# A change to a kernel

A Trainium2 kernel in raw Bass. Each change is traced through the code before it is run; then its result is given, and at the end why.

## The inputs

From the reference program:

~~~python
kernel_name = 'mk_conv_preact_d1_conv_nchw512_4d1f68'
_drawn_inputs = setup_inputs
def setup_inputs(seed: int = 0):
    np.random.seed(seed)
    _w = jnp.asarray
    def _rec_inputs():
        import jax
        import jax.numpy as jnp
        _gk = jax.random.key(seed)
        x = 7.22e-05 + 1 * jax.random.normal(jax.random.fold_in(_gk, 1), (16, 512, 32, 32), jnp.float32)
        return x
    x = _rec_inputs()
    def _L0_conv_setup():
        import jax, jax.numpy as jnp
        import numpy as np
        NUM_HEADS = 8
        HEAD_SIZE = 64
        N_EMBED = 512
        key = jax.random.key(seed)
        ks = jax.random.split(key, 6)
        B, C, H, W = (16, N_EMBED, 32, 32)
        x = jax.random.normal(ks[0], (B, C, H, W), dtype=jnp.float32)
        s = 1.0 / np.sqrt(N_EMBED)
        Wq = jax.random.normal(ks[1], (NUM_HEADS, N_EMBED, HEAD_SIZE), dtype=jnp.float32) * s
        Wk = jax.random.normal(ks[2], (NUM_HEADS, N_EMBED, HEAD_SIZE), dtype=jnp.float32) * s
        Wv = jax.random.normal(ks[3], (NUM_HEADS, N_EMBED, HEAD_SIZE), dtype=jnp.float32) * s
        Wproj = jax.random.normal(ks[4], (NUM_HEADS * HEAD_SIZE, N_EMBED), dtype=jnp.float32) * s
        bproj = jax.random.normal(ks[5], (N_EMBED,), dtype=jnp.float32) * 0.01
        return {'x': x, 'Wq': Wq, 'Wk': Wk, 'Wv': Wv, 'Wproj': Wproj, 'bproj': bproj}
    _L0_conv_all = _L0_conv_setup()
    _L0_conv_in = {k: v for k, v in _L0_conv_all.items() if k in ('Wq', 'Wk', 'Wv', 'Wproj', 'bproj', )}
    del _L0_conv_all
    return {
        "x": x,
        "L0_conv_Wq": _L0_conv_in["Wq"],
        "L0_conv_Wk": _L0_conv_in["Wk"],
        "L0_conv_Wv": _L0_conv_in["Wv"],
        "L0_conv_Wproj": _L0_conv_in["Wproj"],
        "L0_conv_bproj": _L0_conv_in["bproj"],
    }
def setup_inputs(seed=0):
    import zlib
    import numpy as np
    out = dict(_drawn_inputs(seed))
    spreads = {}
    factors = {'L0_conv_bproj': 5.544}
    for name, (base, spread) in spreads.items():
        noise = np.random.default_rng([zlib.crc32(name.encode()), seed]).standard_normal(out[name].shape)
        drawn = base * np.exp(spread * noise) if base else spread * noise
        out[name] = jnp.asarray(drawn.astype(out[name].dtype))
    for name, factor in factors.items():
        out[name] = (out[name] * factor).astype(out[name].dtype)
    return out
~~~

## The kernel

This version passes the check below. Parts that the changes do not touch are left out, as marked.

~~~python
from contextlib import ExitStack
import concourse.bass as bass
from concourse import mybir
F32 = mybir.dt.float32
F32R = mybir.dt.float32r
ALU = mybir.AluOpType
ACT = mybir.ActivationFunctionType
AX = mybir.AxisListType
P = 128
GROUPS = 32
# ... lines 11 to 17 stand in the diff
WORK = {
    "plain": ((1, "mt", 1, 0, 1), (10, "mt", 0, 0, 1), (10, "qn", 0, 0, 3), (12, "qn", 1, 0, 3),
        (12, "qn", 0, 3, 4), (13, "qn", 1, 3, 4)),
    "values": ((1, "mt", 1, 0, 1), (3, "v", 0, 0, 4), (6, "v", 1, 0, 4), (10, "mt", 0, 0, 1),
# ... lines 22 to 30 left out
    "proj": ((1, "mt", 1, 0, 1), (3, "proj", 0, 0, 4), (4, "proj", 1, 0, 4), (5, "proj", 2, 0, 4),
        (6, "proj", 3, 0, 4), (8, "proj", 4, 0, 4), (9, "mt", 0, 0, 1), (10, "proj", 5, 0, 4),
        (11, "proj", 6, 0, 4), (12, "qn", 0, 0, 4), (13, "qn", 1, 0, 4), (14, "proj", 7, 0, 4)),
}
MAXIMA = {
# ... lines 36 to 40 left out
    "proj": (0, 1, 1, 1, 2, 0, 1, 2, 1, 2, 1, 1, 1, 1, 1, 0),
}
STAT_SLOTS = ((1, 2, 3, 3), (5, 6, 7, 8))
MEAN_SLOTS = (5, 8)
NORM_SLOTS = ((12, 12, 14, 15), (13, 13, 14, 15))
DEN_SLOTS = (9, 1)
# ... lines 47 to 52 stand in the diff
    "norm": ((0, 8), (), ()),
    "tokens": ((0, 8), (15,), (8,)),
    "next": ((0, 8), (), (6, 13, 14)),
    "proj": ((0, 8), (), ()),
}
def step_kind(h, has_next, proj):
    if proj:
        return "proj"
# ... lines 61 to 65 left out
def fillers(h, has_next, proj):
    slots = [[] for _ in range(BLOCKS)]
    for slot, kind, a, lo, hi in WORK[step_kind(h, has_next, proj)]:
# ... lines 69 to 72 left out
        slots[slot].append((kind, a, lo, hi))
    return slots
def max_blocks(h, has_next, proj):
    if h == 7 and not has_next:
# ... lines 77 to 82 stand in the diff
        self.prologue += [("mean", 1), ("var", 1)] + [("xt", t) for t in range(4, 8)]
        self.prologue += [("qk", 0), ("qk", 1), ("qn", 0), ("qn", 1), ("v", 0), ("v", 1), ("mt", 0), ("v", 2), ("v", 3)]
        self.place = {("start", 0, e): n for n, e in enumerate(self.prologue)}
        n = len(self.prologue)
        self.steps = {}
        for section, ks in (("first", [0]), ("body", range(1, 9)), ("last", range(1, 8))):
            if section == "last":
                n = body_start + self.per_batch * (batches - 1)
            if section == "body":
                body_start = n
            for k in ks:
                has_next = section != "last"
                slots = fillers(k % 8, has_next, k == 8)
                assert not slots[BLOCKS - 1]
# ... lines 97 to 105 left out
                for s in slots:
                    for kind, a, lo, hi in s:
                        if lo == 0:
                            self.place[section, k, (kind, a)] = n
                            n += 1
            if section == "body":
                self.per_batch = n - body_start
        for t in range(8):
            self.place["last", 8, ("proj", t)] = n + t
        assert self.per_batch % 2 == 0
class Step:
    def __init__(self, eng, it, section, k, plan, last_batch, bases):
        self.eng, self.it, self.section, self.k = eng, it, section, k
        self.plan, self.bases = plan, bases
        self.h = k % 8
        self.has_next = section != "last"
# ... lines 122 to 127 stand in the diff
        if per_batch not in self.bases:
            self.bases[per_batch] = self.eng.snap(self.it * per_batch)
        return self.bases[per_batch] + const
    def heads(self, per_head, ahead=0, more=0):
        return self.at(8 * per_head, per_head * (self.k + ahead) + more)
    def batches(self, per_batch, more):
        return self.at(per_batch, more)
    def bank(self, kind, arg, back=0):
        n = self.plan.place[self.section, self.k - back, (kind, arg)]
        per = self.plan.per_batch
        if self.looped:
            return n % 2, self.at(per // 2, n // 2)
        return n % 2, n // 2
    def done(self, slot):
        pieces = self.slots[slot - 1] if slot else []
        return [(kind, a) for kind, a, lo, hi in pieces if hi == CHUNKS[kind]]
def attention_block(nc, x, Wq, Wk, Wv, Wproj, bproj, out):
    B, C, H_, W_ = x.shape
    T = H_ * W_
    NH, _, D = Wq.shape
    CH = C // P
    TT = T // P
# ... lines 150 to 152 left out
    assert (C, T, NH, D, CH, TT, TC) == (512, 1024, 8, 64, 4, 8, 2)
    plan = Plan(B)
    xv = x.rearrange("b c h w -> b (c h w)").rearrange("b (k p c) -> b p k c", p=P, c=C)
    ov = out.rearrange("b c h w -> b (c h w)").rearrange("b (k p c) -> b p k c", p=P, c=C)
    inv_dram = nc.dram_tensor("inv_dram", (1, 512), F32).ap()
    with ExitStack() as ctx:
        def sb(name, shape, dt=F32):
            return ctx.enter_context(nc.sbuf_tensor(name, shape, dt))
        def sem(name):
            return ctx.enter_context(nc.semaphore(name))
        wqk_h = sb("wqk_h", [P, CH, NH, P], F32R)
# ... lines 164 to 170 stand in the diff
        xh = sb("xh", [P, CH, T], F32R)
        xl = sb("xl", [P, CH, T], F32R)
        VW = 2 * D + 1
        vh = sb("vh", [P, TT, NH // 2, VW], F32R)
        vl = sb("vl", [P, TT, NH // 2, VW], F32R)
        q_hh = sb("q_hh", [P, 2, T], F32R)
        q_lm = sb("q_lm", [P, 2, T], F32R)
        k_hl = sb("k_hl", [P, 2, T], F32R)
        k_h1 = sb("k_h1", [P, 2, T], F32R)
        prob = sb("prob", [P, 2, 512])
        prob_h = sb("prob_h", [P, 3, 512], F32R)
        prob_l = sb("prob_l", [P, 3, 512], F32R)
        acc = sb("acc", [P, 2, 512])
        inv_b = sb("inv_b", [P, 512])
# ... lines 185 to 192 stand in the diff
        bn = sb("bn", [P, 4, 6])
        mv = sb("mv", [P, 4, 2])
        gmean = sb("gmean", [P, 4])
        dev = sb("dev", [P, 4])
        dev2 = sb("dev2", [P, 4])
        spread = sb("spread", [P, 4])
        gvar = sb("gvar", [P, 4])
        rstd = sb("rstd", [P, 4])
        minus_half = sb("minus_half", [P, 4])
        ps = [ctx.enter_context(nc.psum_tensor(f"bank{n}", [P, 512], F32)) for n in range(8)]
        weights_in = sem("weights_in")
        wv_in = sem("wv_in")
        wp_in = sem("wp_in")
        bias_in = sem("bias_in")
        x_in = [sem(f"x_in{t}") for t in range(4)]
        res_in = [sem(f"res_in{n}") for n in range(RES)]
        y_out = [sem(f"y_out{n}") for n in range(RES)]
        den_in = sem("den_in")
        inv_out = sem("inv_out")
        inv_in = sem("inv_in")
        mrow_in = [sem("mrow_in0"), sem("mrow_in1")]
        w_hi = sem("w_hi")
        w_lo = sem("w_lo")
# ... lines 216 to 222 left out
        xt_done = sem("xt_done")
# ... lines 224 to 226 left out
        proj_done = sem("proj_done")
# ... lines 228 to 230 left out
        qk_twice = [[sem(f"qk_twice{slot}{a}") for a in range(2)] for slot in range(2)]
# ... lines 232 to 238 left out
        prob_l_ready = sem("prob_l_ready")
        prob_l_pool = sem("prob_l_pool")
        pv_done = sem("pv_done")
# ... lines 242 to 247 stand in the diff
        def lo_wait(eng, s, i):
            ahead, i = divmod(i, BLOCKS)
            if i in POOL_BLOCKS:
                eng.wait_ge(prob_l_pool, s.heads(per_pool, ahead, POOL_BLOCKS.index(i) + 1))
            else:
                n = sum(j not in POOL_BLOCKS for j in range(i + 1))
                eng.wait_ge(prob_l_ready, s.heads(per_dve, ahead, n))
        def entry_taken(eng, s, kind, a, back=0):
            bank, before = s.bank(kind, a, back)
            eng.wait_ge(taken[bank], before + 1)
        def start_taken(eng, kind, a):
            n = plan.place["start", 0, (kind, a)]
            eng.wait_ge(taken[n % 2], n // 2 + 1)
# ... lines 261 to 266 stand in the diff
            step(Step(eng, 0, "first", 0, plan, B, None))
            with eng.Fori(0, B - 1) as it:
                bases = {}
                for k in range(1, 9):
                    step(Step(eng, it, "body", k, plan, B, bases))
            for k in range(1, 8):
                step(Step(eng, B - 1, "last", k, plan, B, None))
        def ring3(s, i):
            return (BLOCKS * s.h + i) % (BLOCKS * NH) % 3
        def early(s, i):
            return int(s.h == 7 and i + AHEAD - BLOCKS in (0, 1))
        block = ctx.enter_context(nc.Block())
        @block.sync
        def _(sp):
            raw_qk = o[:, :, :].rearrange("p a t -> p (a t)").rearrange("p (c h m) -> p c h m", c=CH, h=NH)
            for t in range(4):
                sp.dma_start(xs[:, t, :], xv[0, :, t, :]).then_inc(x_in[t], 16)
            for r in range(RES):
                sp.sem_inc(y_out[r], 16)
            for c in range(CH):
                for half, w in ((0, Wq), (1, Wk)):
                    sp.dma_start(raw_qk[:, c, :, half * D:(half + 1) * D],
                                 w[:, c * P:(c + 1) * P, :].rearrange("h p d -> p h d")).then_inc(weights_in, 16)
            for t in range(4):
# ... lines 291 to 301 stand in the diff
            def twice(a, slot, count):
                sp.wait_ge(qk_hi, count)
                cols = slice(a * 512, (a + 1) * 512)
                sp.dma_start(q_hh[D:P, slot, cols].bitcast(F32),
                             q_hh[0:D, slot, cols].bitcast(F32)).then_inc(qk_twice[slot][a], 16)
                sp.dma_start(k_hl[0:D, slot, cols].bitcast(F32),
                             k_h1[0:D, slot, cols].bitcast(F32)).then_inc(qk_twice[slot][a], 16)
# ... lines 309 to 312 left out
            start_taken(sp, "mt", 0)
            max_row(0, 0)
            def den_to_square(s, ahead, tc):
                sp.wait_ge(acc_ready, s.heads(2, ahead, tc + 1))
                r = rows(s.h + ahead)[1]
                sp.dma_start(den[:, :], acc[r:r + 1, tc, :]).then_inc(den_in, 16)
            def inv_to_rows(s, ahead, tc):
                sp.wait_ge(inv_ready, s.heads(2, ahead, tc + 1))
                sp.dma_start(inv_dram[0:1, :].rearrange("a (p f) -> (a p) f", p=32), inv[:, :]).then_inc(inv_out, 16)
                sp.wait_ge(inv_out, s.heads(32, ahead, 16 * (tc + 1)))
# ... lines 323 to 328 stand in the diff
                entry_taken(sp, s, "proj", t)
                sp.dma_start(ov[b, :, t, :], res[:, t % RES, :]).then_inc(y_out[t % RES], 16)
            def step(s):
                first = s.section == "first"
                for i in range(BLOCKS):
                    if i == DEN_SLOTS[1] and not first:
                        den_to_square(s, -1, 1)
                    for kind, a in s.done(i):
                        if kind == "qk":
                            twice(a, (s.k + 1) % 2, s.heads(2, 1, a + 1))
                        if kind == "mt":
                            entry_taken(sp, s, "mt", a)
# ... lines 341 to 354 stand in the diff
                        if kind == "xt" and a < 4:
                            sp.wait_ge(xt_done, s.batches(8, 8 + a + 1))
                            sp.dma_start(xs[:, a, :], xv[s.it + 1, :, 4 + a, :]).then_inc(x_in[a], 16)
                    if s.section == "body" and s.k == 8:
                        if i < RES:
                            residual(s, i, s.it)
                        for t, at in enumerate(PROJ_SLOTS):
                            if i == at + 1:
                                store(s, t, s.it)
                                if 1 <= t <= TT - RES:
                                    residual(s, t + RES - 1, s.it)
            run(sp, step)
            s = Step(sp, B - 1, "last", 8, plan, B, None)
# ... lines 368 to 375 left out
            for t in range(TT - RES, TT):
                sp.wait_ge(y_out[t % RES], tile_count(s, t))
        @block.tensor
        def _(pe):
            def split_product(bank, cols, pairs, start, stop):
                n = len(pairs)
                for j, (w, m) in enumerate(pairs):
                    last = nc.tensor.matmul(ps[bank][:, cols], w, m, start=start and j == 0,
                                            stop=stop and j == n - 1)
                return last
            def entry(kind, a, lo, hi, bank, before, head, wait):
                w = ps[WB + bank]
                if lo == 0 and before is not None:
                    pe.wait_ge(taken[bank], before)
                wait()
                if kind in ("qk", "qn"):
                    cols = slice(a * 512, (a + 1) * 512)
                    for c in range(lo, hi):
                        last = split_product(WB + bank, slice(0, 512),
                                             [(wqk_h[:, c, head, :], xh[:, c, cols]),
                                              (wqk_l[:, c, head, :], xh[:, c, cols]),
                                              (wqk_h[:, c, head, :], xl[:, c, cols])], c == 0, c == CH - 1)
                    if hi == CH:
                        last.then_inc(qk_done, 1)
                elif kind == "v":
                    half, e = divmod(a, 4)
                    vcols = slice(half * 256, (half + 1) * 256)
                    for j in range(2):
                        t = slice((2 * e + j) * P, (2 * e + j + 1) * P)
                        for c in range(CH):
                            last = split_product(WB + bank, slice(j * 256, (j + 1) * 256),
                                                 [(xh[:, c, t], wv_h[:, c, vcols]),
                                                  (xh[:, c, t], wv_l[:, c, vcols]),
                                                  (xl[:, c, t], wv_h[:, c, vcols])], c == 0, c == CH - 1)
                    last.then_inc(v_done, 1)
                elif kind == "xt":
                    for c in range(CH):
                        last = nc.tensor.transpose(w[:, c * P:(c + 1) * P], xs[:, a % 4, c * P:(c + 1) * P],
                                                   ident[:, :])
                    last.then_inc(xt_done, 1)
                elif kind == "mean":
                    nc.tensor.matmul(w[:, 0:4], group_avg[:, :], mv[:, :, 0], start=True, stop=True).then_inc(mean_done, 1)
                elif kind == "var":
                    nc.tensor.matmul(w[:, 0:4], group_avg[:, :], spread[:, :], start=True, stop=True).then_inc(var_done, 1)
                elif kind == "mt":
# ... lines 421 to 428 stand in the diff
                keys, queries = slice(t * P, (t + 1) * P), slice(tc * 512, (tc + 1) * 512)
                wait()
                s_bank = ps[ST + n_bank]
                nc.tensor.matmul(s_bank[:, :], k_hl[:, slot, keys], q_hh[:, slot, queries], start=True, stop=False)
                nc.tensor.matmul(s_bank[:, :], k_h1[0:D + 1, slot, keys], q_lm[0:D + 1, slot, queries],
                                 start=False, stop=True).then_inc(scores_ready, 1)
            def row_scores(slot, j):
                t, half = divmod(j, 2)
                nc.tensor.matmul(ps[SM + j % 2][:, :], q_hh[:, slot, t * P:(t + 1) * P],
                                 k_hl[:, slot, half * 512:(half + 1) * 512], start=True, stop=True).then_inc(rows_ready, 1)
            nothing = lambda: None
            n = 0
            def start_entry(kind, a, h=0, wait=nothing):
                pos = plan.place["start", 0, (kind, a)]
                before = pos // 2 if pos >= 2 else None
                entry(kind, a, 0, 4 if kind in ("qk", "qn", "v", "xt") else 1, pos % 2, before, h, wait)
# ... lines 445 to 450 left out
            pe.wait_ge(w_hi, 1)
            pe.wait_ge(w_lo, 1)
# ... lines 453 to 458 left out
            pe.wait_ge(w_hi, 2)
            pe.wait_ge(w_lo, 2)
# ... lines 461 to 465 left out
            for j in range(BLOCKS):
# ... lines 467 to 471 left out
            start_entry("v", 2)
            start_entry("v", 3)
            scores(0, 0, 0, lambda: pe.wait_ge(mrow_in[0], 16))
# ... lines 475 to 481 stand in the diff
                    def wait():
                        if kind == "xt":
                            pe.wait_ge(xn_ready, s.batches(8, 8 + a + 1))
                        if kind == "mean":
                            pe.wait_ge(stat_done, s.batches(22, 22 + 11 * a + 8))
                        if kind == "var":
# ... lines 488 to 495 stand in the diff
                    if j == 0:
                        pe.wait_ge(k_split, s.heads(2, 1, 2))
                        for a in range(2):
                            pe.wait_ge(qk_twice[(s.k + 1) % 2][a], s.at(16 * NH, 32 * ((s.k + 1) // 2 + 1)))
                    pe.wait_ge(rows_used, s.heads(BLOCKS, 1, j - 1))
                    row_scores((s.k + 1) % 2, j)
            def step(s):
                first = s.section == "first"
                end = s.h == 7 and not s.has_next
                for i in range(BLOCKS):
                    ahead, j = divmod(i + AHEAD, BLOCKS)
                    if not (end and ahead):
                        def wait():
                            pe.wait_ge(prob_h_ready, s.heads(BLOCKS, 0, i + 1 + early(s, i)))
                            if j == 0:
                                pe.wait_ge(mrow_in[0], s.heads(16, 1, 16))
                            if j == TT:
                                pe.wait_ge(mrow_in[1], s.heads(16, 0, 16))
                        scores((s.k + ahead) % 2, j, ring3(s, i + AHEAD), wait)
# ... lines 515 to 518 left out
                    if t == 0 and not (first and tc == 0):
                        pe.wait_ge(acc_ready, s.heads(2, 0, tc))
# ... lines 521 to 531 left out
                    bank = PVB
                    nc.tensor.matmul(ps[bank][:, :], v_hi_op, prob_h[:, ring, :], start=t == 0, stop=False)
                    nc.tensor.matmul(ps[bank][:, :], v_lo_op, prob_h[:, ring, :], start=False, stop=False)
                    nc.tensor.matmul(ps[bank][:, :], v_hi_op, prob_l[:, ring, :],
                                     start=False, stop=t == TT - 1).then_inc(pv_done, 1)
                    if i not in s.first[0]:
# ... lines 538 to 547 stand in the diff
            def exp_to(out, bank):
                return nc.scalar.activation(out, ps[ST + bank][:, :], ACT.Exp, scale=SCALE)
            def take(kind, a, bank, slot, count):
                w = ps[WB + bank]
                if kind == "xt":
                    act.wait_ge(xt_done, count)
                    nc.scalar.copy(xh[:, :, a * P:(a + 1) * P],
                                   w[:, :].rearrange("p (c t) -> p c t", c=CH)).then_inc(xt_hi, 1)
                if kind in ("qk", "qn"):
                    cols = slice(a * 512, (a + 1) * 512)
                    act.wait_ge(qk_done, count)
                    nc.scalar.copy(q_hh[0:D, slot, cols], w[0:D, :])
                    nc.scalar.copy(k_h1[0:D, slot, cols], w[D:P, :]).then_inc(qk_hi, 1)
                if kind == "v":
                    half, e = divmod(a, 4)
                    act.wait_ge(v_done, count)
                    for j in range(2):
                        for odd in range(2):
                            last = nc.scalar.copy(
                                vh[:, 2 * e + j, 2 * half:2 * half + 2, odd * (D + 1):odd * (D + 1) + D],
                                w[:, j * 256:(j + 1) * 256].rearrange("p (a o d) -> p o a d", o=2, d=D)[:, odd])
                    last.then_inc(v_hi, 1)
            act.wait_ge(v_cols, 2)
            for kind, a in plan.prologue:
                if (kind, a) == ("xt", 4):
                    act.wait_ge(weights_in, 128)
# ... lines 574 to 589 stand in the diff
                for i in range(BLOCKS):
                    ahead, j = divmod(i + AHEAD, BLOCKS)
                    late = i in s.first[2]
                    if late:
                        for kind, a in s.done(i):
                            take_in_step(s, kind, a)
                    if not (end and ahead):
                        r3 = ring3(s, i + AHEAD)
                        act.wait_ge(scores_ready, s.heads(BLOCKS, ahead, j + 1))
                        lo_wait(act, s, i + 1)
                        exp_to(prob[:, j % 2, :], r3)
                    if i % TT == TT - 1:
                        copy_out(s, i // TT)
                    if not (end and ahead):
                        act.wait_ge(pv_done, s.heads(BLOCKS, 0, i + 1 + early(s, i)))
                        exp_to(prob_h[:, r3, :], r3).then_inc(prob_h_ready, 1)
# ... lines 606 to 611 stand in the diff
                    act.wait_ge(o_ready, s.heads(2, 0, tc - 1))
                nc.scalar.copy(acc[:, tc, :], ps[PVB][:, :]).then_inc(acc_ready, 1)
            def take_in_step(s, kind, a):
                bk, _ = s.bank(kind, a) if kind in ("xt", "qk", "qn", "v") else (0, 0)
                if kind == "qk":
                    take(kind, a, bk, (s.k + 1) % 2, s.heads(2, 1, a + 1))
                if kind == "qn":
                    take(kind, a, bk, s.k % 2, s.heads(2, 2, a + 1))
                if kind == "v":
                    take(kind, a, bk, 0, s.batches(8, (8 if s.h == 7 else 0) + a + 1))
# ... lines 622 to 627 stand in the diff
            def lo_part(ring2, r3, wait):
                wait()
                nc.vector.tensor_tensor(prob_l[:, r3, :], prob[:, ring2, :], prob_h[:, r3, :].bitcast(F32),
                                        ALU.subtract).then_inc(prob_l_ready, 1)
            def token_stats(t, x_count):
                dve.wait_ge(x_in[t], x_count)
                nc.vector.bn_stats(bn[:, t, :], xs[:, t, :]).then_inc(stat_done, 1)
# ... lines 635 to 637 left out
            def take_mean(bank, count, at):
                w = ps[WB + bank]
                dve.wait_ge(mean_done, count)
                nc.vector.tensor_copy(gmean[:, :], w[:, 0:4]).then_inc(stat_done, 1)
                nc.vector.tensor_tensor(dev[:, :], mv[:, :, 0], w[:, 0:4], ALU.subtract).then_inc(stat_done, 1)
                dve.wait_ge(stat_done, at(10))
                nc.vector.tensor_tensor(dev2[:, :], dev[:, :], dev[:, :], ALU.mult).then_inc(stat_done, 1)
                dve.wait_ge(stat_done, at(11))
                nc.vector.tensor_tensor(spread[:, :], dev2[:, :], mv[:, :, 1], ALU.add).then_inc(taken[bank], 1)
            def take_var(bank, count):
                dve.wait_ge(var_done, count)
                nc.vector.tensor_scalar(gvar[:, :], ps[WB + bank][:, 0:4], EPS, None, ALU.add).then_inc(taken[bank], 1)
            def norm(t, count):
                dve.wait_ge(rstd_ready, count)
                nc.vector.tensor_scalar(xs[:, t, :], xs[:, t, :], gmean[:, t:t + 1], rstd[:, t:t + 1],
                                        ALU.subtract, ALU.mult).then_inc(xn_ready, 1)
            def take(kind, a, bank, slot, count, hi_count):
                w = ps[WB + bank]
                if kind == "xt":
                    dve.wait_ge(xt_hi, count)
                    cols = slice(a * P, (a + 1) * P)
                    nc.vector.tensor_tensor(xl[:, :, cols], w[:, :].rearrange("p (c t) -> p c t", c=CH),
                                            xh[:, :, cols].bitcast(F32), ALU.subtract).then_inc(taken[bank], 1)
                if kind in ("qk", "qn"):
                    cols = slice(a * 512, (a + 1) * 512)
                    dve.wait_ge(qk_hi, hi_count)
                    nc.vector.tensor_tensor(k_hl[D:P, slot, cols], w[D:P, :], k_h1[0:D, slot, cols].bitcast(F32),
                                            ALU.subtract).then_inc(k_split, 1)
                    nc.vector.tensor_tensor(q_lm[0:D, slot, cols], w[0:D, :], q_hh[0:D, slot, cols].bitcast(F32),
                                            ALU.subtract).then_inc(taken[bank], 1)
                if kind == "v":
                    half, e = divmod(a, 4)
                    dve.wait_ge(v_hi, count)
                    for j in range(2):
                        for odd in range(2):
                            at = (slice(None), 2 * e + j, slice(2 * half, 2 * half + 2),
                                  slice(odd * (D + 1), odd * (D + 1) + D))
                            last = nc.vector.tensor_tensor(
                                vl[at], w[:, j * 256:(j + 1) * 256].rearrange("p (a o d) -> p o a d", o=2, d=D)[:, odd],
                                vh[at].bitcast(F32), ALU.subtract)
                    last.then_inc(taken[bank], 1)
# ... lines 679 to 686 left out
            def take_rows(half, bank, count):
                dve.wait_ge(mt_done, count)
                nc.vector.tensor_copy(mrow[:, half, :], ps[WB + bank][0:4, 0:P]).then_inc(taken[bank], 1)
# ... lines 690 to 695 left out
            for kind, a in plan.prologue:
                bk = plan.place["start", 0, (kind, a)] % 2
                if (kind, a) == ("xt", 5):
                    dve.wait_ge(w_hi, 1)
                    nc.vector.tensor_tensor(wqk_l[:, :, :, :].rearrange("p c h m -> p (c h m)"),
                                            o[:, :, :].rearrange("p a t -> p (a t)"),
                                            wqk_h[:, :, :, :].rearrange("p c h m -> p (c h m)").bitcast(F32),
# ... lines 703 to 709 stand in the diff
                        for t in range(4):
                            token_stats(t, 32)
                        dve.wait_ge(stat_done, 15)
                        token_mean()
                    take_mean(bk, a + 1, lambda n: 11 * a + n)
                elif kind == "var":
                    take_var(bk, a + 1)
                    for t in range(4):
                        norm(t, a + 1)
                elif kind == "mt":
                    take_rows(0, bk, 1)
                    for j in range(10, BLOCKS):
# ... lines 722 to 735 left out
            def step(s):
                first = s.section == "first"
                end = s.h == 7 and not s.has_next
                per_slot = max_blocks(s.h, s.has_next, s.section == "body" and s.k == 8)
                hj = 0
                for i in range(BLOCKS):
# ... lines 742 to 748 left out
                    if token_means:
                        dve.wait_ge(stat_done, s.batches(22, 22 + 11 * (s.h == 6) + 4))
# ... lines 751 to 762 left out
                    if s.h == 7 and i == 14 and not end:
                        lo_part(0, ring3(s, 13 + AHEAD), lambda: dve.wait_ge(prob_h_ready, s.heads(BLOCKS, 1, 1)))
                    if j not in POOL_BLOCKS and not (end and ahead) and not (s.h == 7 and i == 13):
                        lo_part(j % 2, ring3(s, i + AHEAD),
                                lambda: dve.wait_ge(prob_h_ready, s.heads(BLOCKS, ahead, j + 1)))
# ... lines 768 to 771 left out
                    for kind, a in s.done(i):
                        bk, _ = s.bank(kind, a)
                        if kind == "qk":
                            take(kind, a, bk, (s.k + 1) % 2, None, s.heads(2, 1, a + 1))
                        elif kind == "qn":
                            take(kind, a, bk, s.k % 2, None, s.heads(2, 2, a + 1))
                        elif kind == "v":
                            take(kind, a, bk, 0, s.batches(8, (8 if s.h == 7 else 0) + a + 1), None)
                        elif kind == "xt":
                            take(kind, a, bk, 0, s.batches(8, 8 + a + 1), None)
                        elif kind == "mean":
                            take_mean(bk, s.batches(2, 2 + a + 1), lambda n: s.batches(22, 22 + 11 * a + n))
                        elif kind == "var":
# ... lines 785 to 790 stand in the diff
                        reciprocal(s, 0, 0)
                    if s.h in (3, 6) and s.has_next:
                        half = int(s.h == 6)
                        for t in range(4):
                            if NORM_SLOTS[half][t] == i:
                                norm(t, s.batches(2, 2 + half + 1))
            def reciprocal(s, ahead, tc):
                if not (s.section == "first" and tc == 0):
                    dve.wait_ge(o_ready, s.heads(2, ahead, tc))
                dve.wait_ge(den_in, s.heads(32, ahead, 16 * (tc + 1)))
                nc.vector.reciprocal(inv[:, :], den[:, :]).then_inc(inv_ready, 1)
            def output(s, t, bank):
                dve.wait_ge(proj_done, s.batches(8, t + 1))
                dve.wait_ge(res_bias, s.batches(8, t + 1))
                nc.vector.tensor_tensor(res[:, t % RES, :], ps[WB + bank][:, :], res[:, t % RES, :], ALU.add).then_inc(taken[bank], 1)
# ... lines 806 to 811 left out
        def _(pool):
# ... lines 813 to 830 left out
            def lo_part(ring2, r3, count):
                pool.wait_ge(prob_h_ready, count)
                nc.gpsimd.tensor_tensor(prob_l[:, r3, :], prob[:, ring2, :], prob_h[:, r3, :].bitcast(F32),
                                        ALU.subtract).then_inc(prob_l_pool, 1)
            lo_part(1, 1, 2)
            def normalise(s, ahead, tc):
# ... lines 837 to 850 stand in the diff
            def step(s):
                first = s.section == "first"
                end = s.h == 7 and not s.has_next
                for i in range(BLOCKS):
# ... lines 855 to 877 stand in the diff
    import concourse.bacc as bacc
    from concourse.bass_utils import run_bass_kernel_spmd
    nc = bacc.Bacc("TRN2", target_bir_lowering=False, num_devices=1, dynamic_dma_scratch_size=1024)
# ... lines 881 to 890 left out
~~~

## The check

Each version is built for the chip and then run in the instruction-level simulator with its race detector on. The run must end, and the outputs must be finite and agree with the reference within bounds. A version can fail by a data race, a semaphore race, a deadlock, NaN or inf, wrong values, a read of memory that it has not written, or a refusal by the build. The simulator fills memory that was never written with NaN and refuses most reads of bytes that still belong to an earlier tile.

## Change 1, to the kernel above

~~~diff
--- before.py
+++ after.py
@@ -11,7 +11,8 @@
 EPS = 1e-5
 ST, SM, PVB, WB = 0, 3, 5, 6
 CHUNKS = {"qk": 4, "qn": 4, "v": 4, "xt": 4, "proj": 4, "mean": 1, "var": 1, "mt": 1}
-RES = 3
+RES = 4
+SPLIT = 3
 BLOCKS = 16
 AHEAD = 3
 POOL_BLOCKS = (1, 4, 5, 6, 7, 8, 9, 11, 12, 13, 15)
@@ -47,6 +48,7 @@
 INV_SLOTS = (10, 3)
 ROWS_SLOTS = (12, 6)
 OUT_SLOTS = (15, 7)
+EARLY_ROWS, EARLY_OUT = (12, 3), (15, 5)
 FIRST = {
     "plain": ((0, 8), (), (0, 7, 14)),
     "values": ((0, 8), (), ()),
@@ -77,6 +79,8 @@
         return (0,) * BLOCKS
     return MAXIMA[step_kind(h, has_next, proj)]
 PROJ_SLOTS = tuple(slot for slot, kind, *_ in WORK["proj"] if kind == "proj")
+CAST_SLOTS = tuple(slot - 2 for slot in PROJ_SLOTS)
+SPLIT_SLOTS = tuple(slot - 1 for slot in PROJ_SLOTS)
 class Plan:
     def __init__(self, batches):
         self.prologue = [("mean", 0), ("var", 0)] + [("xt", t) for t in range(4)]
@@ -122,6 +126,9 @@
         self.slots = plan.steps.get((section, k))
         self.first = FIRST[step_kind(self.h, self.has_next, section == "body" and k == 8)]
         self.looped = section == "body"
+        self.proj = self.looped and k == 8
+        self.rows_slots = EARLY_ROWS if self.proj else ROWS_SLOTS
+        self.out_slots = EARLY_OUT if self.proj else OUT_SLOTS
     def at(self, per_batch, const):
         if not self.looped:
             return per_batch * self.it + const
@@ -164,7 +171,8 @@
         wqk_l = sb("wqk_l", [P, CH, NH, P], F32R)
         wv_h = sb("wv_h", [P, CH, C], F32R)
         wv_l = sb("wv_l", [P, CH, C], F32R)
-        wp = sb("wp", [P, CH, C])
+        wp_h = sb("wp_h", [P, CH, C], F32R)
+        wp_l = sb("wp_l", [P, CH, C], F32R)
         bias = sb("bias", [P, C])
         ident = sb("ident", [P, P])
         group_avg = sb("group_avg", [P, P])
@@ -185,8 +193,10 @@
         den = sb("den", [32, 16])
         inv = sb("inv", [32, 16])
         o = sb("o", [P, NH // 2, T])
+        o_h = sb("o_h", [P, SPLIT, NH // 2, P], F32R)
+        o_l = sb("o_l", [P, SPLIT, NH // 2, P], F32R)
         xs = sb("xs", [P, 4, C])
-        res = sb("res", [P, RES, C])
+        res = xs
         smax = sb("smax", [P, BLOCKS])
         nmax = sb("nmax", [P, TT])
         mrow = q_lm[96:100, 0, 0:2 * P].rearrange("p (a q) -> p a q", a=2)
@@ -242,6 +252,8 @@
         acc_ready = sem("acc_ready")
         inv_ready = sem("inv_ready")
         o_ready = sem("o_ready")
+        o_hi = sem("o_hi")
+        o_split = sem("o_split")
         res_bias = sem("res_bias")
         per_pool = len(POOL_BLOCKS)
         per_dve = BLOCKS - per_pool
@@ -261,6 +273,8 @@
         def tile_count(s, t, credit=16):
             r = t % RES
             return s.batches(16 * len(range(r, TT, RES)), credit + 16 * (t // RES + 1))
+        def wv_raw(c):
+            return (prob if c < 2 else acc)[:, c % 2, :]
         def rows(h):
             return (slice(0, D), D) if h % 2 == 0 else (slice(D, P), D - 1)
         def run(eng, step):
@@ -291,11 +305,11 @@
                 sp.wait_ge(xt_done, t + 1)
                 sp.dma_start(xs[:, t, :], xv[0, :, 4 + t, :]).then_inc(x_in[t], 16)
             for c in range(CH):
-                sp.dma_start(wp[:, c, :].rearrange("p (h d) -> p h d", h=NH),
+                sp.dma_start(wv_raw(c).rearrange("p (h d) -> p h d", h=NH),
                              Wv[:, c * P:(c + 1) * P, :].rearrange("h p d -> p h d")).then_inc(wv_in, 16)
             sp.dma_start(bias[:, :], bproj.partition_broadcast(P)).then_inc(bias_in, 16)
-            sp.wait_ge(w_lo, 2)
-            sp.dma_start(wp[:, :, :], Wproj.rearrange("(c p) n -> p c n", p=P)).then_inc(wp_in, 16)
+            sp.wait_ge(xt_done, 8)
+            sp.dma_start(xs[:, :, :], Wproj.rearrange("(c p) n -> p c n", p=P)).then_inc(wp_in, 16)
             def max_row(half, slot):
                 sp.dma_start(q_lm[D:D + 1, slot, half * 512:(half + 1) * 512].bitcast(F32),
                              mrow[:, half, :].bitcast(F32)).then_inc(mrow_in[half], 16)
@@ -323,6 +337,8 @@
                 sp.dma_start(inv_b[rows(s.h + ahead)[0], :],
                              inv_dram[0, :].partition_broadcast(D)).then_inc(inv_in, 16)
             def residual(s, t, b):
+                if t == 0:
+                    sp.wait_ge(xt_done, s.batches(TT, 16 if s.looped else 8))
                 sp.wait_ge(y_out[t % RES], tile_count(s, t - RES))
                 sp.dma_start(res[:, t % RES, :], xv[b, :, t, :]).then_inc(res_in[t % RES], 16)
             def store(s, t, b):
@@ -341,14 +357,17 @@
                             max_row(a, (s.k + 1 - a) % 2)
                         if kind == "qn":
                             twice(a, s.k % 2, s.heads(2, 2, a + 1))
-                    if i == ROWS_SLOTS[1] and not first:
+                    if i == s.rows_slots[1] and not first:
                         inv_to_rows(s, -1, 1)
                     if i == DEN_SLOTS[0]:
                         den_to_square(s, 0, 0)
-                    if i == ROWS_SLOTS[0]:
+                    if i == s.rows_slots[0]:
                         inv_to_rows(s, 0, 0)
                     if s.h == 2 and i == 8 and s.has_next:
                         sp.wait_ge(xt_done, s.batches(8, 8))
+                        sp.wait_ge(w_lo, 3)
+                        for r in range(RES):
+                            sp.wait_ge(y_out[r], s.batches(16 * TT // RES, 16))
                         for t in range(4):
                             sp.dma_start(xs[:, t, :], xv[s.it + 1, :, t, :]).then_inc(x_in[t], 16)
                     for kind, a in s.done(i):
@@ -421,8 +440,10 @@
                     nc.tensor.transpose(w[0:4, 0:P], nmax[:, a * 4:(a + 1) * 4], ident[:, :]).then_inc(mt_done, 1)
                 elif kind == "proj":
                     for c in range(CH):
-                        last = nc.tensor.matmul(w[:, :], o[:, c, a * P:(a + 1) * P], wp[:, c, :],
-                                                start=c == 0, stop=c == CH - 1)
+                        last = split_product(WB + bank, slice(0, 512),
+                                             [(o_h[:, a % SPLIT, c, :], wp_h[:, c, :]),
+                                              (o_h[:, a % SPLIT, c, :], wp_l[:, c, :]),
+                                              (o_l[:, a % SPLIT, c, :], wp_h[:, c, :])], c == 0, c == CH - 1)
                     last.then_inc(proj_done, 1)
             def scores(slot, i, n_bank, wait):
                 tc, t = divmod(i, TT)
@@ -475,7 +496,6 @@
             scores(0, 1, 1, nothing)
             scores(0, 2, 2, nothing)
             pe.wait_ge(v_cols, 2)
-            pe.wait_ge(wp_in, 16)
             def other_work(s, i):
                 for kind, a, lo, hi in s.slots[i]:
                     bk, before = s.bank(kind, a)
@@ -488,8 +508,9 @@
                             entry_taken(pe, s, "mean", a)
                         if kind == "mt":
                             pe.wait_ge(nmax_ready, s.heads(2, 0 if a else 1, 2 if a else 1))
-                        if kind == "proj" and a in (0, 4):
-                            pe.wait_ge(o_ready, s.heads(2, 0, -1 if a == 0 else 0))
+                        if kind == "proj":
+                            pe.wait_ge(w_lo, 3)
+                            pe.wait_ge(o_split, s.batches(TT, a + 1))
                     entry(kind, a, lo, hi, bk, before, (s.h + (2 if kind == "qn" else 1)) % NH, wait)
                 per_slot = max_blocks(s.h, s.has_next, s.section == "body" and s.k == 8)
                 for j in range(sum(per_slot[:i]), sum(per_slot[:i + 1])):
@@ -538,10 +559,9 @@
                         other_work(s, i)
             run(pe, step)
             s = Step(pe, B - 1, "last", 8, plan, B, None)
-            pe.wait_ge(o_ready, 2 * NH * B)
             for t in range(TT):
                 bk, before = s.bank("proj", t)
-                entry("proj", t, 0, 4, bk, before, 0, nothing)
+                entry("proj", t, 0, 4, bk, before, 0, lambda: pe.wait_ge(o_split, s.batches(TT, t + 1)))
         @block.scalar
         def _(act):
             raw_qk = o[:, :, :].rearrange("p a t -> p (a t)").rearrange("p (c h m) -> p c h m", c=CH, h=NH)
@@ -574,16 +594,23 @@
                     nc.scalar.copy(wqk_h[:, :, :, :], raw_qk).then_inc(w_hi, 1)
                 if (kind, a) == ("qk", 0):
                     act.wait_ge(wv_in, 64)
-                    nc.scalar.copy(wv_h[:, :, :], wp[:, :, :]).then_inc(w_hi, 1)
+                    nc.scalar.copy(wv_h[:, 0:2, :], prob[:, :, :])
+                    nc.scalar.copy(wv_h[:, 2:4, :], acc[:, :, :]).then_inc(w_hi, 1)
                 if kind in ("xt", "qk", "qn", "v"):
                     qn = kind == "qn"
                     take(kind, a, plan.place["start", 0, (kind, a)] % 2, int(qn), a + (3 if qn else 1))
+            act.wait_ge(w_lo, 2)
             for n in range(AHEAD):
                 act.wait_ge(scores_ready, n + 1)
                 if n == 2:
                     act.wait_ge(prob_l_ready, 1)
                 exp_to(prob[:, n % 2, :], n)
                 exp_to(prob_h[:, n, :], n).then_inc(prob_h_ready, 1)
+            def cast_out(s, t):
+                act.wait_ge(o_ready, s.heads(2, 0, t // 4 - 1))
+                if t >= SPLIT:
+                    act.wait_ge(proj_done, s.batches(TT, t - SPLIT + 1))
+                nc.scalar.copy(o_h[:, t % SPLIT, :, :], o[:, :, t * P:(t + 1) * P]).then_inc(o_hi, 1)
             def step(s):
                 first = s.section == "first"
                 end = s.h == 7 and not s.has_next
@@ -606,6 +633,11 @@
                     if not late:
                         for kind, a in s.done(i):
                             take_in_step(s, kind, a)
+                    if first and i == 3:
+                        act.wait_ge(wp_in, 16)
+                        nc.scalar.copy(wp_h[:, :, :], xs[:, :, :]).then_inc(w_hi, 1)
+                    if s.proj and i in CAST_SLOTS:
+                        cast_out(s, CAST_SLOTS.index(i))
             def copy_out(s, tc):
                 act.wait_ge(pv_done, s.heads(BLOCKS, 0, 8 * (tc + 1)))
                 if s.section != "first":
@@ -622,6 +654,9 @@
                 if kind == "xt":
                     take(kind, a, bk, 0, s.batches(8, 8 + a + 1))
             run(act, step)
+            s = Step(act, B - 1, "last", 8, plan, B, None)
+            for t in range(TT):
+                cast_out(s, t)
         @block.vector
         def _(dve):
             raw_qk = o[:, :, :].rearrange("p a t -> p (a t)").rearrange("p (c h m) -> p c h m", c=CH, h=NH)
@@ -703,7 +738,8 @@
                                             ALU.subtract).then_inc(w_lo, 1)
                 if (kind, a) == ("qk", 0):
                     dve.wait_ge(w_hi, 2)
-                    nc.vector.tensor_tensor(wv_l[:, :, :], wp[:, :, :], wv_h[:, :, :].bitcast(F32),
+                    nc.vector.tensor_tensor(wv_l[:, 0:2, :], prob[:, :, :], wv_h[:, 0:2, :].bitcast(F32), ALU.subtract)
+                    nc.vector.tensor_tensor(wv_l[:, 2:4, :], acc[:, :, :], wv_h[:, 2:4, :].bitcast(F32),
                                             ALU.subtract).then_inc(w_lo, 1)
                 if kind == "mean":
                     if a:
@@ -785,6 +821,10 @@
                             take_var(bk, s.batches(2, 2 + a + 1))
                         elif kind == "proj":
                             output(s, a, bk)
+                    if first and i == 6:
+                        dve.wait_ge(w_hi, 3)
+                        nc.vector.tensor_tensor(wp_l[:, :, :], xs[:, :, :], wp_h[:, :, :].bitcast(F32),
+                                                ALU.subtract).then_inc(w_lo, 1)
                     if i == INV_SLOTS[1] and not first:
                         reciprocal(s, -1, 1)
                     if i == INV_SLOTS[0]:
@@ -837,14 +877,23 @@
                 h = (s.h + ahead) % NH
                 r = rows(h)[0]
                 if s.section == "body" and s.k == 8:
-                    pool.wait_ge(res_bias, s.batches(8, sum(p < OUT_SLOTS[tc] for p in PROJ_SLOTS)))
+                    pool.wait_ge(res_bias, s.batches(8, sum(p < s.out_slots[tc] for p in PROJ_SLOTS)))
+                    pool.wait_ge(o_split, s.batches(TT, sum(p < s.out_slots[tc] for p in SPLIT_SLOTS)))
+                if s.slots is None:
+                    pool.wait_ge(o_split, s.batches(TT, SPLIT))
                 end = s.h == 7 and not s.has_next
-                blocks = 0 if s.slots is None else min(OUT_SLOTS[tc] + 1 + AHEAD, BLOCKS if end else 99)
+                blocks = 0 if s.slots is None else min(s.out_slots[tc] + 1 + AHEAD, BLOCKS if end else 99)
                 pool.wait_ge(prob_l_pool, s.heads(per_pool, 0, sum(j % BLOCKS in POOL_BLOCKS for j in range(blocks))))
                 pool.wait_ge(inv_in, s.heads(32, ahead, 16 * (tc + 1)))
                 nc.gpsimd.tensor_tensor(o[r, h // 2, tc * 512:(tc + 1) * 512], acc[r, tc, :], inv_b[r, :],
                                         ALU.mult).then_inc(o_ready, 1)
                 pool.wait_ge(o_ready, s.heads(2, ahead, tc + 1))
+            def split_out(s, t):
+                pool.wait_ge(o_hi, s.batches(TT, t + 1))
+                if t >= SPLIT:
+                    pool.wait_ge(proj_done, s.batches(TT, t - SPLIT + 1))
+                nc.gpsimd.tensor_tensor(o_l[:, t % SPLIT, :, :], o[:, :, t * P:(t + 1) * P],
+                                        o_h[:, t % SPLIT, :, :].bitcast(F32), ALU.subtract).then_inc(o_split, 1)
             def add_bias(s, t):
                 pool.wait_ge(res_in[t % RES], tile_count(s, t, 0))
                 nc.gpsimd.tensor_tensor(res[:, t % RES, :], res[:, t % RES, :], bias[:, :], ALU.add).then_inc(res_bias, 1)
@@ -855,23 +904,27 @@
                     ahead, j = divmod(i + AHEAD, BLOCKS)
                     if j in POOL_BLOCKS and not (end and ahead):
                         lo_part(j % 2, ring3(s, i + AHEAD), s.heads(BLOCKS, ahead, j + 1))
-                    if i == OUT_SLOTS[1] and not first:
+                    if i == s.out_slots[1] and not first:
                         normalise(s, -1, 1)
-                    if i == OUT_SLOTS[0]:
+                    if i == s.out_slots[0]:
                         normalise(s, 0, 0)
                     if any(kind == "var" for kind, a in s.done(i)):
                         entry_taken(pool, s, "var", 0 if s.h == 3 else 1)
                         rsqrt()
-                    if s.section == "body" and s.k == 8:
-                        for t, at in enumerate(PROJ_SLOTS):
-                            if i == at:
-                                add_bias(s, t)
+                    if s.proj and i in SPLIT_SLOTS:
+                        split_out(s, SPLIT_SLOTS.index(i))
+                    if s.proj and i in PROJ_SLOTS:
+                        add_bias(s, PROJ_SLOTS.index(i))
             pool.wait_ge(bias_in, 16)
             run(pool, step)
             s = Step(pool, B - 1, "last", 8, plan, B, None)
+            for t in range(SPLIT):
+                split_out(s, t)
             normalise(s, -1, 1)
             for t in range(TT):
                 add_bias(s, t)
+                if t + SPLIT < TT:
+                    split_out(s, t + SPLIT)
 _INS = ["x", "L0_conv_Wq", "L0_conv_Wk", "L0_conv_Wv", "L0_conv_Wproj", "L0_conv_bproj"]
 def kernel(**inputs):
     import numpy as np
~~~

### Trace

1. The hunks in diff order.
 - RES goes from 3 to 4; SPLIT = 3.
 - EARLY_ROWS and EARLY_OUT replace the row and output slots in the projecting step.
 - CAST_SLOTS and SPLIT_SLOTS derive from PROJ_SLOTS.
 - Step gains `proj`, `rows_slots`, `out_slots`.
 - `wp` becomes `wp_h` and `wp_l`; `o_h` and `o_l` are new three-slot rings; `res = xs`.
 - Semaphores `o_hi` and `o_split` are new.
 - Raw Wv lands in `prob` and `acc`, raw Wproj in `xs`.
 - SP: new waits before residual tile 0 and before the next x load.
 - PE: projection is a three-product split; its waits change.
 - ACT: Wv copied in two parts, wait on `w_lo` 2, `wp_h` copy, `cast_out`.
 - DVE: Wv split in two parts, `wp_l`.
 - Pool: `split_out`, new waits in `normalise`, new tail.

2. Space, in bytes per partition. wqk_h/l 32768, wv_h/l 16384, wp_h/l 16384, bias, ident and group_avg 3072: 68608. xh/xl 32768 gives 101376; vh/vl 2*16512 gives 134400; the four q/k buffers 32768 give 167168. prob 4096, prob_h/l 12288, acc 4096, inv_b 2048: 189696. den and inv 128, o 16384, o_h/o_l 12288, xs 8192: 226688. Small statistics add 336: 227024. Active memory is 229376, and `dynamic_dma_scratch_size=1024` would leave about 228,200. It fits by about 1,200, with room for rounding the seven 16-byte tiles up. The Trainium skill (SBUF page) gives a 16 KiB scratch carveout, but this build passes 1024; read that way, the space closes.

3. Raw Wv. Four DMAs write prob[:,0], prob[:,1], acc[:,0], acc[:,1], reaching `wv_in` 64. ACT waits 64, makes two copies, and the second raises `w_hi` to 2. ACT is strict FIFO, so that increment covers both. DVE waits `w_hi` 2, subtracts twice and raises `w_lo` to 2. Can the first exp overwrite prob too early? `act.wait_ge(w_lo, 2)` stands before that loop. The first write of acc is `copy_out`, later on the same ACT queue. Both close. Shapes are [P,2,512] on each side.

4. Raw Wproj in xs. `sp.wait_ge(xt_done, 8)` means all eight prologue transposes are complete, and each followed its normalisation. Does SP block something the transposes need? The loads of tokens 4..7 were issued in the preceding loop, so no. ACT in the first step at i=3 waits `wp_in` 16 and raises `w_hi` to 3; DVE at i=6 waits 3 and raises `w_lo` to 3. The next x load is at h=2, after `sp.wait_ge(w_lo, 3)`. PE waits `w_lo` 3 before projecting, which replaces the deleted wait on `wp_in`.

5. xs as res. In body trip it, k=8, residual 0 waits `xt_done` at 8*it+16. The prologue gives 8 and trips 0..it give 8 each: exactly 8*it+16. The printed proj work list has no xt, so no transpose follows. In the tail it is 8(B-1)+8 = 8B, the final total. Tiles 1..3 follow on the same queue.
 Each y_out starts at 16 and gains 2*16 per batch. Tile 0 waits tile_count(s,-4) = 32*it+16+16*0, meaning earlier batches are stored. Tile 4 waits 32*it+32, the store of tile 0, and is issued at t=1, after that store was issued. t=4 issues tile 7, so all eight are covered.
 The x load at k=2 of trip it waits all four y_out at 16*8//4*it+16 = 32*it+16: every old store is finished. For it=0 the credit alone meets it, and the `w_lo` wait covers Wproj. `res_in` is used for residuals only, two per batch and index, as tile_count(s,t,0) expects.

6. Slots. PROJ is 3,4,5,6,8,10,11,14; SPLIT 2,3,4,5,7,9,10,13; CAST 1,2,3,4,6,8,9,12. All are distinct, so `index` is sound.

7. Cast counts. For k=8, `heads(2,0,-1)` is 16*it+15: head 7, first half, normalised by Pool at slot 15 of k=7. Tiles 4..7 wait 16*it+16, which Pool raises at slot 5 of k=8. Cast 4 is at ACT slot 6. Cast 3 at slot 4 waits `proj_done` 8*it+1, from PE slot 3, which needs `o_split` 8*it+1 from Pool slot 2, which needs `o_hi` from ACT slot 1. No cycle. Cast 7 at slot 12 waits `proj_done` for tile 4, PE slot 8.

8. Could the earlier normalise hang Pool? At slot 5 it waits `inv_in`. SP issues rows at slot 3, after DVE's reciprocal at slot 3, whose den came from SP slot 1. DVE's reciprocal needs `o_ready` 16*it+15 only. SP's residuals 0..2 ahead need old stores and old transposes. Nothing there needs Pool slot 5. Its self-waits: PROJ below 5 counts 2, SPLIT below 5 counts 3; Pool has issued add_bias 0,1 and split 0..2 by then. For prob_l_pool, blocks = 5+1+3 = 9, and block 8 is made at Pool slot 5 just before. ACT slot 6 needs the low part of block 7, from Pool slot 4. Closed.

9. PE bank waits. proj 2 at slot 5 needs proj 0 taken: DVE slot 4 waits `res_bias` 1, from Pool slot 3. PE slot 8 needs split 4 (Pool 7), cast 4 (ACT 6), normalise (Pool 5). PE order supplies ACT 6 beforehand. Closed.

10. Does o get overwritten while still read? The slot-5 normalise writes columns 512..1023, while casts 0..3 read only below 512. The slot-15 normalise writes the next batch's head 0, after waiting `o_split` 8*it+8, and each split waited for its cast through `o_hi`. Closed.

11. o_h and o_l slots. Tile t reuses the slot of t-3; both writers wait `proj_done` at t-2, and the projection had waited for the split's read of o_h. Tiles 0..2 have no such wait across batches. Old proj 5..7 precede many P·V matmuls on PE; matmuls complete in program order (the Trainium skill, TensorE page), and ACT has since waited later `pv_done` values in `copy_out`. Pool follows through `o_hi`. Closed.

12. The last batch. Pool splits 0..2 need casts 0..2, which need `o_ready` 16B-1. Then it normalises, self-waiting `o_split` 8(B-1)+3. Next: bias 0, split 3 (needs proj 0), bias 1, split 4 (needs proj 1), bias 2, split 5 (needs proj 2, whose bank was freed by output 0 with `res_bias` 1). Split 7 follows bias 4, whose residual needs store 0. It runs through. SP's tail lines are left out; `residual` and `tile_count` take RES generically.

13. Operands. The stationary [P,128] and moving [P,512] are both F32R; Pool touches SBUF only; o_h is read back by bitcast, like prob_h. For c=0 the first product starts the bank and c=3's last stops it. The three products keep more precision than a single rounded one, so no value trouble appears.

14. Weighing. No fault is found. The riskiest new access is the DMA of the next x, or of a residual, into the shared xs; `sp.wait_ge(y_out[r], ...)` and the `xt_done` wait in `residual` close both directions. What remains open is the unprinted SP tail and a margin of little more than 1 KiB in space. The change is expected to pass.

Verdict before the run: it passes the check (chance of passing: 82 in 100).

### Result

The version passed the check. It also gave the right result on a Trainium2 chip.

## Why change 1 passed

A near version failed with a data race:

~~~text
RaceCondition: Serialization hazard (Pool instruction with Q7 core 4 reading SBUF partitions 64-79 then Pool instruction with Q7 core 0 reading SBUF partitions 64-79): the earlier instruction is Pool instruction #1952 and engine Pool is only synchronized with Pool instructions through #1949 when the current instruction issues; two Q7 cores both reading, or both writing, the same 16 SBUF partitions at the same time can corrupt data and hang the Pool engine (seen on trn2 hardware). Make the Pool engine wait for the earlier instruction's completion before it issues the current one.
Earlier instruction:
[cut]
~~~

From that version to this one:

~~~diff
--- before.py
+++ after.py
@@ -879,4 +879,7 @@
                 if s.section == "body" and s.k == 8:
                     pool.wait_ge(res_bias, s.batches(8, sum(p < s.out_slots[tc] for p in PROJ_SLOTS)))
+                    pool.wait_ge(o_split, s.batches(TT, sum(p < s.out_slots[tc] for p in SPLIT_SLOTS)))
+                if s.slots is None:
+                    pool.wait_ge(o_split, s.batches(TT, SPLIT))
                 end = s.h == 7 and not s.has_next
                 blocks = 0 if s.slots is None else min(s.out_slots[tc] + 1 + AHEAD, BLOCKS if end else 99)
~~~

The easiest place to break was Pool. `split_out` is new there: it reads and writes all partitions from start 0, so core 4 handles partitions 64-79. `normalise` for head 7 takes `rows(h)[0]`, which is `slice(D, P)`. Its operands start at 64, so core 0 handles 64-79. Issue order on Pool does not keep the cores apart; the message states the rule that Pool must wait for the earlier instruction's completion.

The passing version waits `o_split` before that multiply. In the body's projecting step, `EARLY_OUT[1]` is 5 and three of `SPLIT_SLOTS` (2, 3, 4) lie below it, so the wait is 8*it+3. In the tail `s.slots is None`, and the wait is 8(B-1)+3. In the tail `prob_l_pool` covers the low parts and there is no wait on `res_bias`; neither covers a split there. The closing `o_ready` wait protects what follows `normalise`.

The near version lacks exactly the two `o_split` waits. Its message shows core 4 and then core 0 reading partitions 64-79, with Pool synchronized through #1949 and the earlier instruction being #1952. The earlier one is likely a `split_out` and the later one the head-7 `normalise`; the message does not say whether in the body or the tail.

The trace in hindsight. The forecast was right, but its reasons close this risk only by accident. Step 8 counted "SPLIT below 5 counts 3" correctly and step 12 found the tail's 8(B-1)+3, yet both treated these waits only as possible hangs. Neither asked which Q7 cores share partitions 64-79. Step 14 named `xs` as the riskiest access instead.

Step 8 is loosely worded in "needs `o_ready` 16*it+15 only": `reciprocal` also waits `den_in`, here 256*it+256. The same step names its source, SP slot 1, so the step stands.

The space sum recounts to 227024, and about 1,200 bytes remain under about 228,200; the build settles that doubt. The SP tail rested on left-out lines; the run settles it for this version.

To carry over. When a Pool instruction starting at partition 0 is added before one whose operands start at 64, check that Pool waits for the first one's completion, even where no data passes between them.
